# A change to a kernel

A Trainium2 kernel in raw Bass. Each change is traced through the code before it is run; then its result is given, and at the end why.

## The inputs

The reference program's inputs, by name, type and shape:

~~~text
x: float32 [16, 512, 128]
adj: int32 [16, 512, 512]
L0_gnn_W_msg: float32 [128, 128]
L0_gnn_W_upd: float32 [128, 128]
L0_gnn_bias: float32 [128]
L0_ffn_Wq_pk: float32 [128, 1024]
L0_ffn_pk_keys: float32 [2, 128, 8, 64]
L0_ffn_Wq: float32 [128, 1024]
L0_ffn_keys_table: float32 [131072, 128]
L0_ffn_values_table: float32 [131072, 128]
L0_ffn_Wo: float32 [1024, 128]
~~~

## The kernel

This version passes the check below. Parts that the changes do not touch are left out, as marked.

~~~python
from concourse import bass, mybir
from concourse.alu_op_type import AluOpType as ALU
F32 = mybir.dt.float32
BF16 = mybir.dt.bfloat16
U32 = mybir.dt.uint32
I32 = mybir.dt.int32
ACT = mybir.ActivationFunctionType
AX = mybir.AxisListType
P = 128
B, N, D = 16, 512, 128
T = N // P
H = 8
SIDES, NKEYS, DKEY = 2, 128, 64
TOPK = 16
ROWS = NKEYS * NKEYS
GH = H - 1
DENSE = H - 1
SLOTS = GH * T
TOKENS = P // TOPK
GATHERS = P // TOKENS
BANDS = 4
PER_BAND = GATHERS // BANDS
BAND = P // BANDS
HALF_PASSES = NKEYS // 2
PASSES = 2 * HALF_PASSES
CHUNK = 4
KEYS = 2 * CHUNK
CHUNKS = PASSES // CHUNK
ONE = (1, 1, 1, 1, 1)
SIX = (2, 1, 1, 1, 1)
FEW = (1, 1, 0, 0, 0)
NONE = (0, 0, 0, 0, 0)
MIDDLE = [ONE] + [FEW] * 2 + [ONE] * 12 + [FEW] * 2 + [ONE] * 11
ENDING = [SIX] + [FEW] * 2 + [SIX] * 12 + [FEW] * 2 + [SIX] * 2 + [ONE] * 6 + [NONE] * 3
OWN = {15: 0, 16: 1}
LEFT = {1: 2, 2: 3}
OWN_LAST = {15: 0, 16: 1, 25: 2, 26: 3}
PREP = {1: 0, 0: 20}
RUN = [TOPK // (i + 1) for i in range(TOPK)]
START = [sum(RUN[:i]) for i in range(TOPK)]
NCAND = sum(RUN)
GROUPS = []
for _i in range(TOPK):
    if GROUPS and RUN[GROUPS[-1][0]] == RUN[_i]:
        GROUPS[-1][1] += 1
    else:
        GROUPS.append([_i, 1])
PAIRS = [(0, 2), (2, 2)]
FIRST_TILES = [(0, 1), (1, 1), (2, 2)]
LOWEST = -3.4e38
EPS = 1e-5
SCALE = float(D) ** -0.5
def buf(h):
    return 2 if h == GH - 1 else h % 2
def sum_no(h):
    return 2 if h == GH - 1 else h % 2
def got_no(n):
    return n % 3 if n < SLOTS - 1 else 1
def got_back(n):
    return next(d for d in range(1, 6) if got_no((n - d) % SLOTS) == got_no(n))
def attend_no(b, n, left, first, last):
    dense = set(OWN_LAST if last else OWN) | (set() if first else set(LEFT))
    place = n + len([m for m in dense if m < n]) + left
    return place if first else b * (SLOTS + T) + (place - 2)
def program(nc, x, adj, w_msg, w_upd, bias, wqpk_t, keys_t, wq, table, dense, wo, out):
    def sb(name, shape, dt=F32):
        return nc.alloc_sbuf_tensor(name, shape, dt)
    def pb(name):
        return nc.alloc_psum_tensor(name, [P, 512], F32)
    sem = nc.alloc_semaphore
# ... lines 71 to 74 left out
    bias_all = sb("bias_all", [P, D])
    w_sim = sb("w_sim", [P, H * SIDES * NKEYS])
    wq_sb = sb("wq_sb", [P, H * D])
    wo_sb = sb("wo_sb", [P, H, D])
    ident = sb("ident", [P, P])
    ident_b = sb("ident_b", [P, P], BF16)
    mask = sb("mask", [P, N])
    group_of = sb("group_of", [P, GATHERS])
    token_of = sb("token_of", [P, TOKENS])
    in_token = sb("in_token", [P, TOKENS])
    band_mask = sb("band_mask", [P, PER_BAND, BAND])
    iota_i = sb("iota_i", [P, NKEYS], I32)
    iota_f = sb("iota_f", [P, NKEYS])
    x_in = sb("x_in", [P, T, D])
    adj_i = sb("adj_i", [P, T, N], I32)
    adj_f = sb("adj_f", [P, T, N])
    stats = sb("stats", [P, T, 6])
    meanvar = sb("meanvar", [P, T, 2])
    var = sb("var", [P, T])
# ... lines 94 to 97 left out
    xnT = xn[:, :, :].rearrange("p t d -> p (t d)")
    hu = sb("hu", [P, T, 2 * D + 1])
    deg = sb("deg", [P, T])
    degpos = sb("degpos", [P, T])
    x2 = sb("x2", [P, T, D])
    upd = x2
    x2nT = sb("x2nT", [P, N])
    sim = sb("sim", [P, T, SIDES * NKEYS])
    sim_rest = sb("sim_rest", [P, 2 * SIDES, NKEYS])
    top = sb("top", [P, SIDES, T, 2, TOPK])
    top_i = sb("top_i", [P, T, SIDES, TOPK], U32)
    cand_rest = sb("cand_rest", [P, T, NCAND])
    best = sb("best", [P, T, TOPK])
    place = sb("place", [P, T, TOPK], U32)
    onehot = sb("onehot", [P, 2, TOPK, NCAND])
    gap = sb("gap", [P, T, TOPK])
    wsum = sb("wsum", [P, 3, T])
    rows = sb("rows", [P, T * GATHERS], U32)
    spread = sb("spread", [P, T, GATHERS, BAND])
    chosen = sb("chosen", [P, 2, 2, TOPK])
    lifted = sb("lifted", [P, 2, 2, TOKENS, TOPK])
    qT = [sb(f"qT{i}", [P, N]) for i in range(3)]
    got = [sb(f"got{i}", [P, GATHERS, 2 * D]) for i in range(3)]
    kv = sb("kv", [P, T, 2 * D])
    keyT = sb("keyT", [P, N])
    neg = sb("neg", [P, N])
# ... lines 124 to 154 left out
    front_ps = [pb("front_ps0"), pb("front_ps1")]
    comb_ps = pb("comb_ps")
    score_ps = pb("score_ps")
    probT_ps = pb("probT_ps")
    const_ps = pb("const_ps")
    dense_ps = pb("dense_ps")
    wideT_ps = pb("wideT_ps")
    keyT_ps = probT_ps[:, 0:P]
    proj_ps = probT_ps[:, 0:D]
    headT_ps = score_ps[:, 0:P]
    moved_ps = score_ps[:, 256:256 + 4 * GATHERS].rearrange("p (q g) -> p q g", q=4)
    sum_ps = comb_ps[:, 256:512].rearrange("p (i k) -> p i k", i=2)
    iota_ps = const_ps[:, 0:NCAND]
    cand = const_ps[:, 56:56 + 4 * NCAND].rearrange("p (t k c) -> p t k c", t=2, k=2)
    count_ps = const_ps[:, 256:512].rearrange("p (t k) -> p t k", t=2)
    fold_ps = [score_ps, probT_ps]
    gnn_loaded, keys_loaded, heads_loaded = sem("gnn_loaded"), sem("keys_loaded"), sem("heads_loaded")
    x_loaded, adj_loaded, out_stored = sem("x_loaded"), sem("adj_loaded"), sem("out_stored")
    tab_loaded = [sem(f"tab_loaded{i}") for i in range(2)]
    zeroed, consts = sem("zeroed"), sem("consts")
    fold_ready, fold_copied, ones_ready = sem("fold_ready"), sem("fold_copied"), sem("ones_ready")
    x_used, adj_cast = sem("x_used"), sem("adj_cast")
    var_ready, sd_ready = sem("var_ready"), sem("sd_ready")
    xn_ready, xnT_ready, xnT_copied = sem("xn_ready"), sem("xnT_ready"), sem("xnT_copied")
    hu_ready, hu_copied, msg_ready = sem("hu_ready"), sem("hu_copied"), sem("msg_ready")
    q_ready, q_copied = sem("q_ready"), sem("q_copied")
    sim_ready, sim_copied, sim_used = sem("sim_ready"), sem("sim_copied"), sem("sim_used")
    gap_ready, wexp_ready, rows_ready = sem("gap_ready"), sem("wexp_ready"), sem("rows_ready")
    wsum_ready = sem("wsum_ready")
    lifted_ready, moved_ready, spread_ready = sem("lifted_ready"), sem("moved_ready"), sem("spread_ready")
    gathered = [sem(f"gathered{t}") for t in range(T)]
    gathered_end = [sem(f"gathered_end{i}") for i in range(PER_BAND)]
    combined, kv_copied = sem("combined"), sem("kv_copied")
    keyT_ready, keyT_copied = sem("keyT_ready"), sem("keyT_copied")
    scored, neg_ready, prob_ready = sem("scored"), sem("neg_ready"), sem("prob_ready")
    probT_ready, probT_copied = sem("probT_ready"), sem("probT_copied")
    headT_ready, headT_copied = sem("headT_ready"), sem("headT_copied")
    projected, added = sem("projected"), sem("added")
# ... lines 193 to 198 left out
    expo_ready, wide_ready = sem("expo_ready"), sem("wide_ready")
    wideT_ready, wideT_copied = sem("wideT_ready"), sem("wideT_copied")
    dense_done, kv_d_copied = sem("dense_done"), sem("kv_d_copied")
    chain = sem("chain")
    held = sem("held")
    def past(n):
        return max(n, 0) if isinstance(n, int) else n
    def schedule(eng, first, batch):
        first()
        batch(0, first=True)
        with eng.Fori(1, B - 1) as b:
            batch(b)
        batch(B - 1, last=True)
# ... lines 212 to 214 left out
    def _(sp):
        def load_x(b):
            sp.dma_start(x_in[:, :, :], x[b].rearrange("(t p) d -> p t d", p=P)).then_inc(x_loaded, 16)
        def load_adj(b):
            sp.dma_start(adj_i[:, :, :], adj[b].rearrange("(t p) j -> p t j", p=P)).then_inc(adj_loaded, 16)
        def store(b):
            sp.wait_ge(fin_ready, (b + 1) * T)
            sp.dma_start(out[b].rearrange("(t p) d -> p t d", p=P), fin[:, :, :]).then_inc(out_stored, 16)
            sp.wait_ge(out_stored, (b + 1) * 16)
            sp.sem_inc(fin_free, 1)
        def load_chunk(b, c, first=False):
            if not (first and c < 2):
                sp.wait_ge(dense_done, b * PASSES + (c - 1) * CHUNK)
            k = (c % (CHUNKS // 2)) * KEYS
            sp.dma_start(tab[c % 2][:, :, :], dense[:, k:k + KEYS, :]).then_inc(tab_loaded[c % 2], 16)
        def first():
# ... lines 231 to 239 left out
            sp.sem_inc(fin_free, 1)
            sp.wait_ge(fold_copied, SIDES * H // 4)
        def batch(b, first=False, last=False):
            if not last:
# ... lines 244 to 255 left out
    def _(pool):
        pool.memset(ident[:, :], 0.0).then_inc(zeroed, 1)
        pool.memset(mask[:, :], 0.0).then_inc(zeroed, 1)
        pool.iota(iota_i[:, :], pattern=[[1, NKEYS]], base=0, channel_multiplier=0).then_inc(consts, 1)
        pool.wait_ge(zeroed, 2)
        pool.affine_select(out=ident[:, :], in_=ident[:, :], compare_op=ALU.not_equal, fill=1.0, base=0,
# ... lines 262 to 264 left out
        def first():
            pass
        def batch(b, first=False, last=False):
            for n in range(SLOTS):
# ... lines 269 to 275 left out
                for c in range(PER_BAND):
                    for g in range(c, GATHERS, PER_BAND):
                        pool.indirect_dma_start(
                            out=got[got_no(n)][:, g, :], out_offset=None, in_=table,
                            in_offset=bass.IndirectOffsetOnAxis(
                                ap=rows[:, t * GATHERS + g:t * GATHERS + g + 1], axis=0),
                        ).then_inc(gathered_end[c] if last and n == SLOTS - 1 else gathered[t], 16)
        schedule(pool, first, batch)
    @block.tensor
    def _(pe):
        def fold():
            pe.wait_ge(keys_loaded, 2 * 16)
            for g in range(SIDES * H // 4):
# ... lines 289 to 294 left out
                last.then_inc(fold_ready, 1)
            pe.wait_ge(fold_copied, SIDES * H // 4)
        def transpose_xn(m):
            pe.wait_ge(xn_ready, m + 1)
            for t in range(T):
                last = pe.transpose(front_ps[0][:, t * P:(t + 1) * P], xn[:, t, :], ident[:, :])
            last.then_inc(xnT_ready, 1)
        def gnn_hu(b):
            pe.wait_ge(xnT_copied, b * 2 + 1)
            for i in range(2):
                for t in (2 * i, 2 * i + 1):
                    last = pe.matmul(front_ps[1 - i][:, (t % 2) * 2 * D:(t % 2 + 1) * 2 * D],
                                     xnT[:, t * P:(t + 1) * P], w_hu[:, :], start=True, stop=True)
                last.then_inc(hu_ready, 1)
        def gnn_msg(b):
            pe.wait_ge(adj_cast, b + 1)
            pe.wait_ge(hu_copied, b * 2 + 2)
            for i in range(2):
                for t in (2 * i, 2 * i + 1):
                    for j in range(T):
                        last = pe.matmul(front_ps[1 - i][:, (t % 2) * 2 * D:(t % 2) * 2 * D + D + 1],
                                         adj_f[:, j, t * P:(t + 1) * P], hu[:, j, 0:D + 1],
                                         start=(j == 0), stop=(j == T - 1))
                last.then_inc(msg_ready, 1)
        def front(b, h, last=False):
# ... lines 320 to 341 left out
        def front_dense(b, half, f):
            pe.wait_ge(sim_copied, f * 2 + 2)
            pe.wait_ge(xnT_copied, b * 2 + 2)
            for t in (2 * half, 2 * half + 1):
                last = pe.matmul(front_ps[1][:, (t % 2) * 256:(t % 2 + 1) * 256], x2nT[:, t * P:(t + 1) * P],
                                 w_sim[:, DENSE * 256:(DENSE + 1) * 256], start=True, stop=True)
            last.then_inc(sim_d_ready, 1)
        def query_dense(b):
            pe.wait_ge(q_copied, b * GH + 2)
            pe.matmul(front_ps[0][:, :], wq_sb[:, DENSE * D:(DENSE + 1) * D], x2nT[:, :], start=True,
                      stop=True).then_inc(q_d_ready, 1)
        def add_hits(b, half, g):
            m = b * 8 + (half * 4 + g)
            pe.wait_ge(hits_ready, m + 1)
            pe.wait_ge(sum_taken, m)
            for a in range(TOPK):
                mm = pe.matmul(sum_ps[:, g % 2, :], ident_b[:, :], hits[:, a, :], start=(a == 0),
                               stop=(a == TOPK - 1))
            mm.then_inc(sum_ready, 1)
        def move(m, t0, nt):
            pe.wait_ge(lifted_ready, m + (t0 + nt))
            for q in range(2):
                for u in range(nt):
                    mm = pe.matmul(moved_ps[:, 2 * q + u, :], lifted[:, u, q, :, :].rearrange("p e r -> p (e r)"),
                                   group_of[:, :], start=True, stop=True)
            mm.then_inc(moved_ready, nt)
        def turn(b, k):
            m = b * PASSES + k
            pe.wait_ge(wide_ready, m + 1)
            pe.wait_ge(wideT_copied, m)
            for q in range(4):
                mm = pe.transpose(wideT_ps[:, q * P:(q + 1) * P], wide[k % 2][:, q, :], ident[:, :])
            mm.then_inc(wideT_ready, 1)
        def multiply(b, k):
# ... lines 376 to 390 left out
            mm.then_inc(dense_done, 1)
        def passes(b, k0, count, first):
            for k in range(k0, k0 + count):
                if k >= 2:
                    multiply(b, k - 2)
                elif not first:
                    multiply(b - 1, PASSES + k - 2)
                turn(b, k)
            return k0 + count
        def key_transpose(a, t, src, copied, done):
            pe.wait_ge(copied, done)
            pe.wait_ge(added, a)
            pe.transpose(keyT_ps, src[:, t, 0:D], ident[:, :]).then_inc(keyT_ready, 1)
        def scores(a, t, queries, keys):
            pe.wait_ge(keyT_copied, a + 1)
            pe.matmul(score_ps[:, 0:(t + 1) * P], queries[:, t * P:(t + 1) * P], keys[:, 0:(t + 1) * P],
                      start=True, stop=True).then_inc(scored, 1)
        def prob_transpose(a, t):
            pe.wait_ge(prob_ready, a + 1)
            for j in range(t + 1):
                last = pe.transpose(probT_ps[:, j * P:(j + 1) * P], prob[:, j * P:(j + 1) * P], ident[:, :])
            last.then_inc(probT_ready, 1)
        def values(a, t, src):
            pe.wait_ge(probT_copied, a + 1)
            for j in range(t + 1):
                last = pe.matmul(headT_ps, src[:, j, D:2 * D], probT[:, j * P:(j + 1) * P],
                                 start=(j == 0), stop=(j == t))
            last.then_inc(headT_ready, 1)
        def project(a, h):
            pe.wait_ge(headT_copied, a + 1)
            pe.matmul(proj_ps, headT[:, :], wo_sb[:, h, :], start=True, stop=True).then_inc(projected, 1)
# ... lines 422 to 447 left out
        def batch(b, first=False, last=False):
            plan = ENDING if last else MIDDLE
            k = 0
            for n in range(SLOTS):
# ... lines 452 to 454 left out
                if t == 0:
# ... lines 456 to 461 left out
                    if h == GH - 2 and not last:
                        pe.wait_ge(q_copied, b * GH + GH)
                        transpose_xn(b * 2 + 3)
                        front_dense(b + 1, 0, b * GH + (GH - 1))
# ... lines 466 to 471 left out
                if not end:
                    pe.wait_ge(gathered[t], s * (GATHERS * 16) + GATHERS * 16)
                pe.wait_ge(spread_ready, s * T + (T if t >= 2 else 2))
                pe.wait_ge(kv_copied, slot)
                sums = 4 + min(4, max(0, n - PREP[1] - 3)) + (0 if last else min(4, max(0, n - PREP[0] - 3)))
                pe.wait_ge(sum_taken, b * 8 + sums)
# ... lines 478 to 485 left out
                a = attend_no(b, n, 0, first, last)
                k = passes(b, k, w[0], first)
                if n == 11 and not last:
                    pe.wait_ge(q_copied, b * GH + 4)
                    transpose_xn(b * 2 + 2)
                if n == 13 and not last:
                    pe.wait_ge(q_copied, b * GH + 5)
                    gnn_hu(b + 1)
                if n == 14 and not last:
                    gnn_msg(b + 1)
                key_transpose(a, t, kv, kv_copied, slot + 1)
                k = passes(b, k, w[1], first)
                if t == 0:
                    pe.wait_ge(q_copied, s + 1)
                if t == 2 and not (last and h == GH - 1):
                    pe.wait_ge(spread_ready, (s + 1) * T + 2)
                    pe.wait_ge(rows_ready, (s + 1) * T + 2)
                if t == 0:
                    pe.wait_ge(spread_ready, s * T + T)
                    pe.wait_ge(rows_ready, s * T + T)
                scores(a, t, qT[buf(h)], keyT)
                k = passes(b, k, w[2], first)
                k = passes(b, k, w[3], first)
                prob_transpose(a, t)
                k = passes(b, k, w[4], first)
                if PREP[1] + 3 <= n <= PREP[1] + 6:
                    add_hits(b, 1, n - PREP[1] - 3)
                if PREP[0] + 3 <= n <= PREP[0] + 6 and not last:
                    add_hits(b + 1, 0, n - PREP[0] - 3)
                values(a, t, kv)
                project(a, h)
                tile, of = None, b
                if n in (OWN_LAST if last else OWN):
                    tile = (OWN_LAST if last else OWN)[n]
                elif n in LEFT and not first:
                    tile, of = LEFT[n], b - 1
                if tile is not None:
                    a = attend_no(b, n, 1, first, last)
                    key_transpose(a, tile, kv_d, kv_d_copied, of * 4 + (tile // 2 * 2 + 2))
                    if tile == 0:
# ... lines 526 to 534 left out
    def _(act):
        def copy(dst, src, scale=1.0):
            return act.activation(dst, src, ACT.Copy, scale=scale)
        def fold():
            for g in range(SIDES * H // 4):
                act.wait_ge(fold_ready, g + 1)
                copy(w_sim[:, g * 512:(g + 1) * 512], fold_ps[g % 2][:, :]).then_inc(fold_copied, 1)
        def root(m):
            act.wait_ge(var_ready, m + 1)
            act.activation(sd[:, :], var[:, :], ACT.Sqrt).then_inc(sd_ready, 1)
        def gnn_xnT(b):
            act.wait_ge(xnT_ready, b * 2 + 1)
            copy(xnT, front_ps[0][:, :]).then_inc(xnT_copied, 1)
        def gnn_adj(b):
            act.wait_ge(adj_loaded, b * 16 + 16)
            copy(adj_f[:, :, :], adj_i[:, :, :]).then_inc(adj_cast, 1)
        def gnn_hu(b):
            for i in range(2):
                act.wait_ge(hu_ready, b * 2 + i + 1)
                ps = front_ps[1 - i][:, :].rearrange("p (t c) -> p t c", t=2)
                copy(hu[:, 2 * i:2 * i + 2, 0:D], ps[:, :, 0:D])
                copy(hu[:, 2 * i:2 * i + 2, D + 1:], ps[:, :, D:2 * D]).then_inc(hu_copied, 1)
        def gnn_out(b):
            act.wait_ge(xnT_ready, b * 2 + 2)
            copy(x2nT[:, :], front_ps[0][:, :]).then_inc(xnT_copied, 1)
        def front(b, h):
            f = b * GH + h
            for i in range(2):
                act.wait_ge(sim_ready, f * 2 + i + 1)
                act.wait_ge(sim_used, past(f * T + (2 * i - 2)))
                copy(sim[:, 2 * i:2 * i + 2, :], front_ps[i][:, :]).then_inc(sim_copied, 1)
            act.wait_ge(q_ready, f + 1)
            copy(qT[buf(h)][:, :], front_ps[0][:, :], scale=SCALE).then_inc(q_copied, 1)
        def front_dense(b, half):
            act.wait_ge(sim_d_ready, b * 2 + (half + 1))
            copy(sim_d[:, 2 * half:2 * half + 2, :], front_ps[1][:, :]).then_inc(sim_d_copied, 1)
        def query_dense(b):
            act.wait_ge(q_d_ready, b + 1)
            copy(qT_d[:, :], front_ps[0][:, :], scale=SCALE).then_inc(q_d_copied, 1)
        def weights(m, t, nt):
            act.wait_ge(gap_ready, m + (t + nt))
            act.activation(chosen[:, 0:nt, 1, :], gap[:, t:t + nt, :], ACT.Exp).then_inc(wexp_ready, nt)
        def weights_dense(b, half):
            act.wait_ge(gap_d_ready, b * 2 + (half + 1))
            act.activation(wexp_d[:, :, :], gap_d[:, :, :], ACT.Exp).then_inc(wexp_d_ready, 1)
        def raise_(b, k):
            m = b * PASSES + k
            half = k // HALF_PASSES
            if k % HALF_PASSES == 0:
                act.wait_ge(shift_ready, b * 2 + (half + 1))
            act.wait_ge(wide_ready, past(m - 1))
            for u in range(2):
                for v in range(2):
                    key = (2 * k + u) % NKEYS
                    last = act.activation(expo[k % 2][:, 2 * u + v, :], sim_d[:, 2 * half + v, 0:NKEYS], ACT.Exp,
                                          bias=shift1[:, 2 * half + v, key:key + 1])
            last.then_inc(expo_ready, 1)
        def take_wideT(b, k):
            m = b * PASSES + k
            act.wait_ge(wideT_ready, m + 1)
            act.wait_ge(dense_done, past(m - 1))
            copy(wideT[k % 2][:, :], wideT_ps[:, :]).then_inc(wideT_copied, 1)
        def take_dense(b, half):
            act.wait_ge(dense_done, b * PASSES + (half + 1) * HALF_PASSES)
            act.wait_ge(z_ready, b * 2 + (half + 1))
            for v in range(2):
                t = 2 * half + v
                copy(kv_d[:, t, :], dense_ps[:, v * 2 * D:(v + 1) * 2 * D],
                     scale=z_inv[:, t:t + 1]).then_inc(kv_d_copied, 1)
        def passes(b, k0, count, first, last):
            for k in range(k0, k0 + count):
                if k == HALF_PASSES + 2:
                    take_dense(b, 0)
                if k == 2 and not first:
                    take_dense(b - 1, 1)
                if k:
                    take_wideT(b, k - 1)
                elif not first:
                    take_wideT(b - 1, PASSES - 1)
                if k + 2 < PASSES:
                    raise_(b, k + 2)
                elif not last:
                    raise_(b + 1, k + 2 - PASSES)
            return k0 + count
        def take_keyT(a, t, keys):
            act.wait_ge(keyT_ready, a + 1)
            copy(keys[:, t * P:(t + 1) * P], keyT_ps).then_inc(keyT_copied, 1)
        def exponent(a, t):
            act.wait_ge(neg_ready, a + 1)
            act.activation(prob[:, 0:(t + 1) * P], neg[:, 0:(t + 1) * P], ACT.Exp, bias=neg_max[:, :],
                           scale=-1.0, accum_out=prob_sum[:, :]).then_inc(prob_ready, 1)
        def take_probT(a, t):
            act.wait_ge(probT_ready, a + 1)
            copy(probT[:, 0:(t + 1) * P], probT_ps[:, 0:(t + 1) * P]).then_inc(probT_copied, 1)
        def take_headT(a):
            act.wait_ge(headT_ready, a + 1)
            copy(headT[:, :], headT_ps).then_inc(headT_copied, 1)
        def first():
            root(0)
# ... lines 634 to 647 left out
        def batch(b, first=False, last=False):
            plan = ENDING if last else MIDDLE
            k = 0
            for n in range(SLOTS):
# ... lines 652 to 666 left out
                if last and n == SLOTS - 3:
                    take_wideT(b, PASSES - 1)
                    take_dense(b, 1)
                half, of_d, o = None, b, n - PREP[1]
                if o <= 6:
                    half = 1
                elif n >= PREP[0] and not last:
                    half, of_d, o = 0, b + 1, n - PREP[0]
                a = attend_no(b, n, 0, first, last)
                k = passes(b, k, w[0], first, last)
                act.wait_ge(combined, slot + 1)
                act.wait_ge(wsum_ready, s * T + (T if t >= 2 else 2))
                copy(kv[:, t, :], comb_ps[:, 0:2 * D], scale=wsum[:, sum_no(h), t:t + 1]).then_inc(kv_copied, 1)
                k = passes(b, k, w[1], first, last)
                take_keyT(a, t, keyT)
                if n == 9 and not last:
                    root(b * 2 + 2)
                if n == 11 and not last:
                    gnn_xnT(b + 1)
                if n == 12 and not last:
                    gnn_adj(b + 1)
                if n == 13 and not last:
                    gnn_hu(b + 1)
                if n == 17 and not last:
                    root(b * 2 + 3)
                k = passes(b, k, w[2], first, last)
                if t in (1, 3) and not (last and h == GH - 1):
                    weights((s + 1) * T, *PAIRS[t // 2])
                if half is not None and o == 2:
                    weights_dense(of_d, half)
                exponent(a, t)
                k = passes(b, k, w[3], first, last)
                take_probT(a, t)
                k = passes(b, k, w[4], first, last)
                take_headT(a)
                tile = None
                if n in (OWN_LAST if last else OWN):
                    tile = (OWN_LAST if last else OWN)[n]
                elif n in LEFT and not first:
                    tile = LEFT[n]
                if tile is not None:
                    a = attend_no(b, n, 1, first, last)
                    take_keyT(a, tile, keyT_d)
                    exponent(a, tile)
                    take_probT(a, tile)
# ... lines 712 to 714 left out
    def _(dve):
        count = [0]
        def link(instruction):
            instruction.then_inc(chain, 1)
            count[0] += 1
            return count[0]
        def after(n):
            dve.wait_ge(chain, n)
        def restart():
            after(count[0])
            dve.sem_clear(chain)
            count[0] = 0
        def setup():
            dve.wait_ge(consts, 3)
            link(dve.tensor_reduce(token_of[:, :], ident[:, :].rearrange("p (e r) -> p e r", r=TOPK), AX.X, ALU.add))
            link(dve.tensor_reduce(group_of[:, :], ident[:, :].rearrange("p (g e) -> p g e", e=TOKENS), AX.X, ALU.add))
            link(dve.tensor_reduce(in_token[:, :], ident[:, :].rearrange("p (g e) -> p e g", e=TOKENS), AX.X, ALU.add))
            link(dve.tensor_copy(ident_b[:, :], ident[:, :]))
            link(dve.tensor_copy(iota_f[:, :], iota_i[:, :]))
            c = link(dve.memset(band_mask[:, :, :], 0.0))
            after(c)
            for i in range(PER_BAND):
                link(dve.tensor_copy(band_mask[:, i, i * TOKENS:(i + 1) * TOKENS], token_of[:, :]))
            for u in range(2):
                link(dve.tensor_scalar(put[:, u, 1, :], iota_f[:, 0:TOPK], -1.0, float(TOPK), ALU.mult, ALU.add))
            link(dve.tensor_copy(iota_ps, iota_i[:, 0:NCAND]))
            after(link(dve.memset(hu[:, :, D:D + 1], 1.0)))
            dve.sem_inc(ones_ready, 1)
            restart()
        def norm_stats(src):
            for t in range(T):
                a = link(dve.bn_stats(stats[:, t, :], src[:, t, :]))
            for t in range(T):
                after(a - T + 1 + t)
                c = link(dve.bn_aggr(meanvar[:, t, :], stats[:, t, :]))
            after(c)
            dve.tensor_scalar(var[:, :], meanvar[:, :, 1], EPS, None, ALU.add).then_inc(var_ready, 1)
        def norm_scale(src, m):
            dve.wait_ge(sd_ready, m + 1)
# ... lines 754 to 764 left out
        def gnn_in(b):
            dve.wait_ge(x_loaded, b * 16 + 16)
            dve.sem_inc(held, 1)
            norm_stats(x_in)
        def gnn_msg(b, first_batch=False):
            for i in range(2):
                dve.wait_ge(msg_ready, b * 2 + i + 1)
                dve.sem_inc(held, 1)
                ps = front_ps[1 - i][:, :].rearrange("p (t c) -> p t c", t=2)
                d, g = deg[:, 2 * i:2 * i + 2], degpos[:, 2 * i:2 * i + 2]
                a = link(dve.tensor_scalar(d, ps[:, :, D], 1.0, None, ALU.max))
                c = link(dve.tensor_scalar(g, ps[:, :, D], 0.0, None, ALU.is_gt))
                after(a)
                after(link(dve.reciprocal(d, d)))
                after(link(dve.tensor_tensor(d, d, g, ALU.mult)))
                for t in (2 * i, 2 * i + 1):
                    a = link(dve.scalar_tensor_tensor(upd[:, t, :], ps[:, t % 2, 0:D], deg[:, t:t + 1],
                                                      hu[:, t, D + 1:], ALU.mult, ALU.add))
            after(a)
            after(link(dve.tensor_tensor(upd[:, :, :], upd[:, :, :],
                                         bias_all[:, :].unsqueeze(1).broadcast_to([P, T, D]), ALU.add)))
            after(link(dve.scalar_tensor_tensor(x2[:, :, :], upd[:, :, :], 0.0, x_in[:, :, :], ALU.max, ALU.add)))
            dve.sem_inc(x_used, 1)
            if first_batch:
                link(dve.tensor_copy(acc[:, :, :], x2[:, :, :]))
                norm_stats(x2)
        def top_sixteen(phase, lanes):
            for src, left, v, ix in lanes:
                if phase:
                    after(count[0] - len(lanes) + 1)
                if phase == 0:
                    link(dve.max(v[:, 0:8], src))
                if phase == 1:
                    link(dve.max_index(ix[:, 0:8], v[:, 0:8], src))
                if phase == 2:
                    link(dve.match_replace(left, v[:, 0:8], src, LOWEST))
                if phase == 3:
                    link(dve.max(v[:, 8:16], left))
                if phase == 4:
                    link(dve.max_index(ix[:, 8:16], v[:, 8:16], left))
        def rank(f, t0, nt, phase):
            if phase == 0:
                dve.wait_ge(sim_copied, f * 2 + (t0 // 2 + 1))
                dve.sem_inc(held, 1)
            top_sixteen(phase, [(sim[:, t0 + u, p * NKEYS:(p + 1) * NKEYS], sim_rest[:, 2 * u + p, :],
                                 top[:, p, t0 + u, 0, :], top_i[:, t0 + u, p, :])
                                for u in range(nt) for p in range(SIDES)])
            if phase == 4:
                after(count[0])
                dve.sem_inc(sim_used, nt)
        def rank_dense(b, half, phase):
            if phase == 0:
                dve.wait_ge(sim_d_copied, b * 2 + (half + 1))
                dve.sem_inc(held, 1)
            top_sixteen(phase, [(sim_d[:, 2 * half + u, p * NKEYS:(p + 1) * NKEYS], sim_rest[:, 2 * u + p, :],
                                 top_v_d[:, u, p, :], top_i_d[:, u, p, :])
                                for u in range(2) for p in range(SIDES)])
            if phase == 4:
                after(count[0])
        def pair_up(dst, side0, side1, nt):
            for g, n in GROUPS:
                w = RUN[g]
                o = dst[:, :, START[g]:START[g] + n * w].rearrange("p t (a w) -> p t a w", a=n)
                link(dve.tensor_tensor(o, side0[:, :, g:g + n].unsqueeze(3).broadcast_to([P, nt, n, w]),
                                       side1[:, :, 0:w].unsqueeze(2).broadcast_to([P, nt, n, w]), ALU.add))
        def pairs_of(t0, nt):
            these = slice(t0, t0 + nt)
            link(dve.tensor_copy(top[:, 0, these, 1, :], top_i[:, these, 0, :]))
            after(link(dve.tensor_scalar(top[:, 1, these, 1, :], top_i[:, these, 1, :], float(NKEYS), None, ALU.mult)))
            pair_up(cand[:, 0:nt, :, :].rearrange("p t k c -> p (t k) c"),
                    top[:, 0, these, :, :].rearrange("p t k a -> p (t k) a"),
                    top[:, 1, these, :, :].rearrange("p t k a -> p (t k) a"), 2 * nt)
            after(count[0])
        def best_of(t0, nt):
            these = slice(t0, t0 + nt)
            for phase in range(5):
                top_sixteen(phase, [(cand[:, t - t0, 0, :], cand_rest[:, t, :], best[:, t, :], place[:, t, :])
                                    for t in range(t0, t0 + nt)])
            dve.tensor_tensor(gap[:, these, :], best[:, these, :], best[:, these, 0:1].broadcast_to([P, nt, TOPK]),
                              ALU.subtract).then_inc(gap_ready, nt)
            after(count[0])
        def one_hot(t0, nt):
            m = nt * TOPK
            after(link(dve.tensor_tensor(
                onehot[:, 0:nt, :, :].rearrange("p t k c -> p (t k) c"),
                place[:, t0:t0 + nt, :].rearrange("p t k -> p (t k)").unsqueeze(2).broadcast_to([P, m, NCAND]),
                iota_ps.unsqueeze(1).broadcast_to([P, m, NCAND]), ALU.is_equal)))
        def hot_rows(nt):
            hot = onehot[:, 0:nt, :, :]
            after(link(dve.tensor_tensor(hot, hot,
                                         cand[:, 0:nt, 1, :].unsqueeze(2).broadcast_to([P, nt, TOPK, NCAND]),
                                         ALU.mult)))
        def sum_rows(nt):
            link(dve.tensor_reduce(chosen[:, 0:nt, 0, :], onehot[:, 0:nt, :, :], AX.X, ALU.add))
        def lift(m, t0, nt, h):
            these = slice(t0, t0 + nt)
            dve.wait_ge(wexp_ready, m + (t0 + nt))
            dve.sem_inc(held, 1)
            after(count[0])
            dve.tensor_tensor(lifted[:, 0:nt, :, :, :].rearrange("p u q e r -> p (u q) e r"),
                              in_token[:, :].unsqueeze(1).unsqueeze(3).broadcast_to([P, 2 * nt, TOKENS, TOPK]),
                              chosen[:, 0:nt, :, :].rearrange("p u q r -> p (u q) r").unsqueeze(2).broadcast_to(
                                  [P, 2 * nt, TOKENS, TOPK]), ALU.mult).then_inc(lifted_ready, nt)
            after(link(dve.tensor_reduce(wsum[:, sum_no(h), these], chosen[:, 0:nt, 1, :], AX.X, ALU.add)))
            dve.reciprocal(wsum[:, sum_no(h), these], wsum[:, sum_no(h), these]).then_inc(wsum_ready, nt)
        def take_moved(m, t0, nt, h):
            dve.wait_ge(moved_ready, m + (t0 + nt))
            dve.sem_inc(held, 1)
            dve.tensor_scalar(rows[:, t0 * GATHERS:(t0 + nt) * GATHERS].rearrange("p (u g) -> p u g", u=nt),
                              moved_ps[:, 0:nt, :], float(h * ROWS), None, ALU.add).then_inc(rows_ready, nt)
            dve.tensor_tensor(
                spread[:, t0:t0 + nt, :, :].rearrange("p t (j c) m -> p (t j) c m", j=BANDS),
                band_mask[:, :, :].unsqueeze(1).broadcast_to([P, nt * BANDS, PER_BAND, BAND]),
                moved_ps[:, 2:2 + nt, :].rearrange("p u (j c) -> p (u j) c", j=BANDS).unsqueeze(3).broadcast_to(
                    [P, nt * BANDS, PER_BAND, BAND]), ALU.mult).then_inc(spread_ready, nt)
        def pairs_dense(b):
            link(dve.tensor_copy(top_f_d[:, :, :, :], top_i_d[:, :, :, :]))
            pair_up(cand_d, top_v_d[:, :, 0, :], top_v_d[:, :, 1, :], 2)
            after(count[0])
        def best_dense(half, part):
            for u in range(2):
                v = best_d[:, u, :]
                if part == 0:
                    after(link(dve.max(v[:, 0:8], cand_d[:, u, :])))
                    link(dve.match_replace(rest_d[:, u, :], v[:, 0:8], cand_d[:, u, :], LOWEST))
                if part == 1:
                    after(link(dve.max(v[:, 8:16], rest_d[:, u, :])))
                    link(dve.match_replace(left_d[:, u, :], v[:, 8:16], rest_d[:, u, :], LOWEST))
            after(count[0])
            if part == 1:
                dve.tensor_tensor(gap_d[:, :, :], best_d[:, :, :], best_d[:, :, 0:1].broadcast_to([P, 2, TOPK]),
                                  ALU.subtract).then_inc(gap_d_ready, 1)
                for u in range(2):
                    a = link(dve.tensor_scalar(shift1[:, 2 * half + u, :], sim_d[:, 2 * half + u, NKEYS:],
                                               best_d[:, u, 0:1], None, ALU.subtract))
                after(a)
                dve.sem_inc(shift_ready, 1)
# ... lines 902 to 920 left out
        def norm_dense(b, half):
            these = slice(2 * half, 2 * half + 2)
            dve.wait_ge(wexp_d_ready, b * 2 + (half + 1))
            dve.sem_inc(held, 1)
            after(link(dve.tensor_reduce(z_inv[:, these], wexp_d[:, :, :], AX.X, ALU.add)))
            after(link(dve.reciprocal(z_inv[:, these], z_inv[:, these])))
            dve.sem_inc(z_ready, 1)
        def take_sum(b, half, g):
            u, side = g // 2, 1 - g % 2
            dve.wait_ge(sum_ready, b * 8 + (half * 4 + g + 1))
            dve.sem_inc(held, 1)
            if side:
                a = link(dve.tensor_scalar(rank1[:, 2 * half + u, :], sum_ps[:, g % 2, :], -1.0, float(TOPK),
                                           ALU.mult, ALU.add))
            else:
                a = link(dve.tensor_copy(count_sb[:, u, :], sum_ps[:, g % 2, :]))
            after(a)
            dve.sem_inc(sum_taken, 1)
        def weigh(b, k):
            m = b * PASSES + k
            half = k // HALF_PASSES
            if k % HALF_PASSES == 0:
                after(link(dve.tensor_copy(count_ps, count_sb[:, :, :])))
            dve.wait_ge(expo_ready, m + 1)
            dve.wait_ge(wideT_ready, past(m - 1))
            for u in range(2):
                for v in range(2):
                    key = (2 * k + u) % NKEYS
                    last = dve.scalar_tensor_tensor(
                        wide[k % 2][:, 2 * u + v, :], count_ps[:, v, :], rank1[:, 2 * half + v, key:key + 1],
                        expo[k % 2][:, 2 * u + v, :], ALU.is_gt, ALU.mult)
            last.then_inc(wide_ready, 1)
        def passes(b, k0, count_, last):
            for k in range(k0, k0 + count_):
                if k + 1 < PASSES:
                    weigh(b, k + 1)
                elif not last:
                    weigh(b + 1, 0)
            return k0 + count_
        def negate(a, t):
            dve.wait_ge(scored, a + 1)
            dve.sem_inc(held, 1)
            n = (t + 1) * P
            dve.tensor_tensor_reduce(out=neg[:, 0:n], in0=score_ps[:, 0:n], in1=mask[:, N - n:N], scale=-1.0,
                                     scalar=-LOWEST, op0=ALU.add, op1=ALU.min,
                                     accum_out=neg_max[:, :]).then_inc(neg_ready, 1)
        def add(a, t, b, finish, renew):
            dve.wait_ge(prob_ready, a + 1)
            dve.sem_inc(held, 1)
# ... lines 970 to 982 left out
        def first():
# ... lines 984 to 987 left out
            norm_scale(x2, 1)
            for t, nt in FIRST_TILES:
                for phase in range(5):
                    rank(0, t, nt, phase)
                pairs_of(t, nt)
                best_of(t, nt)
                one_hot(t, nt)
                hot_rows(nt)
                sum_rows(nt)
                lift(0, t, nt, 0)
                take_moved(0, t, nt, 0)
            for phase in range(5):
                rank_dense(0, 0, phase)
            pairs_dense(0)
            best_dense(0, 0)
            best_dense(0, 1)
            count_dense()
            norm_dense(0, 0)
            for g in range(4):
# ... lines 1007 to 1011 left out
        def batch(b, first=False, last=False):
            plan = ENDING if last else MIDDLE
            k = 0
            for n in range(SLOTS):
# ... lines 1016 to 1026 left out
                def hit_part(part):
                    if half is not None and 3 <= o <= 6:
                        hit(of_d, half, o - 3, part)
                a = attend_no(b, n, 0, first, last)
                k = passes(b, k, w[0], last)
                hit_part(0)
                if more and t % 2 == 0:
                    rank(s + 1, t0, nt, 0)
                    rank(s + 1, t0, nt, 1)
                if more and t % 2 == 1:
                    pairs_of(t0, nt)
                if half is not None and o == 1:
                    rank_dense(of_d, half, 3)
                if half is not None and o == 2:
                    best_dense(half, 0)
                k = passes(b, k, w[1], last)
                hit_part(1)
                if more and t % 2 == 0:
                    rank(s + 1, t0, nt, 2)
                if more and t % 2 == 1:
                    best_of(t0, nt)
                if half is not None and o == 1:
                    rank_dense(of_d, half, 4)
                if half is not None and o == 2:
                    best_dense(half, 1)
                if n == 8 and not last:
# ... lines 1053 to 1074 left out
                if n == 18 and not last:
                    norm_scale(x2, b * 2 + 3)
                k = passes(b, k, w[3], last)
                hit_part(3)
                if more and t % 2 == 0:
                    rank(s + 1, t0, nt, 4)
                if more and t % 2 == 1:
                    hot_rows(nt)
                if half is not None and o == 0:
                    rank_dense(of_d, half, 1)
                k = passes(b, k, w[4], last)
                if more and t % 2 == 1:
                    sum_rows(nt)
                    lift(m, t0, nt, h + 1 if h < GH - 1 else 0)
                if half is not None and o == 0:
                    rank_dense(of_d, half, 2)
                if half is not None and 3 <= o <= 6:
                    take_sum(of_d, half, o - 3)
                final = h == GH - 1 and (last or t < 2)
                add(a, t, b, final, final and not last)
                tile, of = None, b
                if n in (OWN_LAST if last else OWN):
                    tile = (OWN_LAST if last else OWN)[n]
                elif n in LEFT and not first:
                    tile, of = LEFT[n], b - 1
                if tile is not None:
                    a = attend_no(b, n, 1, first, last)
                    negate(a, tile)
# ... lines 1103 to 1111 left out
def kernel(x, adj, L0_gnn_W_msg, L0_gnn_W_upd, L0_gnn_bias, L0_ffn_Wq_pk, L0_ffn_pk_keys, L0_ffn_Wq,
# ... lines 1113 to 1130 left out
    args = [nc.dram_tensor(f"in_{n}", a.shape, mybir.dt.from_np(a.dtype), kind="ExternalInput").ap()
            for n, a in arrays.items()]
    out = nc.dram_tensor("out", (B, N, D), F32, kind="ExternalOutput").ap()
# ... lines 1134 to 1137 left out
~~~

## The check

Each version is built for the chip and then run in the instruction-level simulator with its race detector on. The run must end, and the outputs must be finite and agree with the reference within bounds. A version can fail by a data race, a semaphore race, a deadlock, NaN or inf, wrong values, a read of memory that it has not written, or a refusal by the build. The simulator fills memory that was never written with NaN and refuses most reads of bytes that still belong to an earlier tile. The race detector takes semaphore waits and drains, with what follows from them, as order. Queue order serves between TensorE's matmuls and transposes, except in the row-tile case below; on another engine it does not order a compute instruction's write after an earlier compute instruction's read, whatever the distance. It also counts as data races, when nothing orders them, two engines on one PSUM bank and 32-partition quadrant, reads included; two matmuls from different row tiles of one tiling mode into one bank and quadrant; and two Pool instructions in which different Q7 cores both read or both write the same 16 partitions, the cores being counted from each operand's start partition. A wait on an engine's compute instruction covers its earlier compute instructions. Most reads of SBUF or PSUM bytes last written under another tensor's name are refused, padding included.

## Change 1, to the kernel above

~~~diff
--- before.py
+++ after.py
@@ -52,8 +52,6 @@
 SCALE = float(D) ** -0.5
 def buf(h):
     return 2 if h == GH - 1 else h % 2
-def sum_no(h):
-    return 2 if h == GH - 1 else h % 2
 def got_no(n):
     return n % 3 if n < SLOTS - 1 else 1
 def got_back(n):
@@ -81,7 +79,6 @@
     mask = sb("mask", [P, N])
     group_of = sb("group_of", [P, GATHERS])
     token_of = sb("token_of", [P, TOKENS])
-    in_token = sb("in_token", [P, TOKENS])
     band_mask = sb("band_mask", [P, PER_BAND, BAND])
     iota_i = sb("iota_i", [P, NKEYS], I32)
     iota_f = sb("iota_f", [P, NKEYS])
@@ -104,14 +101,17 @@
     x2nT = sb("x2nT", [P, N])
     sim = sb("sim", [P, T, SIDES * NKEYS])
     sim_rest = sb("sim_rest", [P, 2 * SIDES, NKEYS])
-    top = sb("top", [P, SIDES, T, 2, TOPK])
+    top_v = sb("top_v", [P, T, SIDES, TOPK])
     top_i = sb("top_i", [P, T, SIDES, TOPK], U32)
+    top_f = sb("top_f", [P, T, SIDES, TOPK])
+    cand = sb("cand", [P, T, NCAND])
     cand_rest = sb("cand_rest", [P, T, NCAND])
     best = sb("best", [P, T, TOPK])
     place = sb("place", [P, T, TOPK], U32)
     onehot = sb("onehot", [P, 2, TOPK, NCAND])
     gap = sb("gap", [P, T, TOPK])
-    wsum = sb("wsum", [P, 3, T])
+    wexp = sb("wexp", [P, T, TOPK])
+    wsum = sb("wsum", [P, T])
     rows = sb("rows", [P, T * GATHERS], U32)
     spread = sb("spread", [P, T, GATHERS, BAND])
     chosen = sb("chosen", [P, 2, 2, TOPK])
@@ -164,8 +164,9 @@
     headT_ps = score_ps[:, 0:P]
     moved_ps = score_ps[:, 256:256 + 4 * GATHERS].rearrange("p (q g) -> p q g", q=4)
     sum_ps = comb_ps[:, 256:512].rearrange("p (i k) -> p i k", i=2)
-    iota_ps = const_ps[:, 0:NCAND]
-    cand = const_ps[:, 56:56 + 4 * NCAND].rearrange("p (t k c) -> p t k c", t=2, k=2)
+    in_token_ps = const_ps[:, 0:TOKENS]
+    iota_ps = const_ps[:, 16:16 + NCAND]
+    cand_row = const_ps[:, 128:128 + 2 * NCAND].rearrange("p (t c) -> p t c", t=2)
     count_ps = const_ps[:, 256:512].rearrange("p (t k) -> p t k", t=2)
     fold_ps = [score_ps, probT_ps]
     gnn_loaded, keys_loaded, heads_loaded = sem("gnn_loaded"), sem("keys_loaded"), sem("heads_loaded")
@@ -180,7 +181,6 @@
     q_ready, q_copied = sem("q_ready"), sem("q_copied")
     sim_ready, sim_copied, sim_used = sem("sim_ready"), sem("sim_copied"), sem("sim_used")
     gap_ready, wexp_ready, rows_ready = sem("gap_ready"), sem("wexp_ready"), sem("rows_ready")
-    wsum_ready = sem("wsum_ready")
     lifted_ready, moved_ready, spread_ready = sem("lifted_ready"), sem("moved_ready"), sem("spread_ready")
     gathered = [sem(f"gathered{t}") for t in range(T)]
     gathered_end = [sem(f"gathered_end{i}") for i in range(PER_BAND)]
@@ -494,7 +494,6 @@
                 if n == 14 and not last:
                     gnn_msg(b + 1)
                 key_transpose(a, t, kv, kv_copied, slot + 1)
-                k = passes(b, k, w[1], first)
                 if t == 0:
                     pe.wait_ge(q_copied, s + 1)
                 if t == 2 and not (last and h == GH - 1):
@@ -513,6 +512,7 @@
                 if PREP[0] + 3 <= n <= PREP[0] + 6 and not last:
                     add_hits(b + 1, 0, n - PREP[0] - 3)
                 values(a, t, kv)
+                k = passes(b, k, w[1], first)
                 project(a, h)
                 tile, of = None, b
                 if n in (OWN_LAST if last else OWN):
@@ -573,7 +573,7 @@
             copy(qT_d[:, :], front_ps[0][:, :], scale=SCALE).then_inc(q_d_copied, 1)
         def weights(m, t, nt):
             act.wait_ge(gap_ready, m + (t + nt))
-            act.activation(chosen[:, 0:nt, 1, :], gap[:, t:t + nt, :], ACT.Exp).then_inc(wexp_ready, nt)
+            act.activation(wexp[:, t:t + nt, :], gap[:, t:t + nt, :], ACT.Exp).then_inc(wexp_ready, nt)
         def weights_dense(b, half):
             act.wait_ge(gap_d_ready, b * 2 + (half + 1))
             act.activation(wexp_d[:, :, :], gap_d[:, :, :], ACT.Exp).then_inc(wexp_d_ready, 1)
@@ -675,9 +675,7 @@
                 a = attend_no(b, n, 0, first, last)
                 k = passes(b, k, w[0], first, last)
                 act.wait_ge(combined, slot + 1)
-                act.wait_ge(wsum_ready, s * T + (T if t >= 2 else 2))
-                copy(kv[:, t, :], comb_ps[:, 0:2 * D], scale=wsum[:, sum_no(h), t:t + 1]).then_inc(kv_copied, 1)
-                k = passes(b, k, w[1], first, last)
+                copy(kv[:, t, :], comb_ps[:, 0:2 * D]).then_inc(kv_copied, 1)
                 take_keyT(a, t, keyT)
                 if n == 9 and not last:
                     root(b * 2 + 2)
@@ -699,6 +697,7 @@
                 take_probT(a, t)
                 k = passes(b, k, w[4], first, last)
                 take_headT(a)
+                k = passes(b, k, w[1], first, last)
                 tile = None
                 if n in (OWN_LAST if last else OWN):
                     tile = (OWN_LAST if last else OWN)[n]
@@ -728,7 +727,7 @@
             dve.wait_ge(consts, 3)
             link(dve.tensor_reduce(token_of[:, :], ident[:, :].rearrange("p (e r) -> p e r", r=TOPK), AX.X, ALU.add))
             link(dve.tensor_reduce(group_of[:, :], ident[:, :].rearrange("p (g e) -> p g e", e=TOKENS), AX.X, ALU.add))
-            link(dve.tensor_reduce(in_token[:, :], ident[:, :].rearrange("p (g e) -> p e g", e=TOKENS), AX.X, ALU.add))
+            link(dve.tensor_reduce(in_token_ps, ident[:, :].rearrange("p (g e) -> p e g", e=TOKENS), AX.X, ALU.add))
             link(dve.tensor_copy(ident_b[:, :], ident[:, :]))
             link(dve.tensor_copy(iota_f[:, :], iota_i[:, :]))
             c = link(dve.memset(band_mask[:, :, :], 0.0))
@@ -807,7 +806,7 @@
                 dve.wait_ge(sim_copied, f * 2 + (t0 // 2 + 1))
                 dve.sem_inc(held, 1)
             top_sixteen(phase, [(sim[:, t0 + u, p * NKEYS:(p + 1) * NKEYS], sim_rest[:, 2 * u + p, :],
-                                 top[:, p, t0 + u, 0, :], top_i[:, t0 + u, p, :])
+                                 top_v[:, t0 + u, p, :], top_i[:, t0 + u, p, :])
                                 for u in range(nt) for p in range(SIDES)])
             if phase == 4:
                 after(count[0])
@@ -829,16 +828,16 @@
                                        side1[:, :, 0:w].unsqueeze(2).broadcast_to([P, nt, n, w]), ALU.add))
         def pairs_of(t0, nt):
             these = slice(t0, t0 + nt)
-            link(dve.tensor_copy(top[:, 0, these, 1, :], top_i[:, these, 0, :]))
-            after(link(dve.tensor_scalar(top[:, 1, these, 1, :], top_i[:, these, 1, :], float(NKEYS), None, ALU.mult)))
-            pair_up(cand[:, 0:nt, :, :].rearrange("p t k c -> p (t k) c"),
-                    top[:, 0, these, :, :].rearrange("p t k a -> p (t k) a"),
-                    top[:, 1, these, :, :].rearrange("p t k a -> p (t k) a"), 2 * nt)
+            link(dve.tensor_copy(top_f[:, these, 0, :], top_i[:, these, 0, :]))
+            c = link(dve.tensor_scalar(top_f[:, these, 1, :], top_i[:, these, 1, :], float(NKEYS), None, ALU.mult))
+            pair_up(cand[:, these, :], top_v[:, these, 0, :], top_v[:, these, 1, :], nt)
+            after(c)
+            pair_up(cand_row[:, 0:nt, :], top_f[:, these, 0, :], top_f[:, these, 1, :], nt)
             after(count[0])
         def best_of(t0, nt):
             these = slice(t0, t0 + nt)
             for phase in range(5):
-                top_sixteen(phase, [(cand[:, t - t0, 0, :], cand_rest[:, t, :], best[:, t, :], place[:, t, :])
+                top_sixteen(phase, [(cand[:, t, :], cand_rest[:, t, :], best[:, t, :], place[:, t, :])
                                     for t in range(t0, t0 + nt)])
             dve.tensor_tensor(gap[:, these, :], best[:, these, :], best[:, these, 0:1].broadcast_to([P, nt, TOPK]),
                               ALU.subtract).then_inc(gap_ready, nt)
@@ -852,21 +851,22 @@
         def hot_rows(nt):
             hot = onehot[:, 0:nt, :, :]
             after(link(dve.tensor_tensor(hot, hot,
-                                         cand[:, 0:nt, 1, :].unsqueeze(2).broadcast_to([P, nt, TOPK, NCAND]),
+                                         cand_row[:, 0:nt, :].unsqueeze(2).broadcast_to([P, nt, TOPK, NCAND]),
                                          ALU.mult)))
         def sum_rows(nt):
             link(dve.tensor_reduce(chosen[:, 0:nt, 0, :], onehot[:, 0:nt, :, :], AX.X, ALU.add))
-        def lift(m, t0, nt, h):
+        def lift(m, t0, nt):
             these = slice(t0, t0 + nt)
             dve.wait_ge(wexp_ready, m + (t0 + nt))
             dve.sem_inc(held, 1)
-            after(count[0])
+            after(link(dve.tensor_reduce(wsum[:, these], wexp[:, these, :], AX.X, ALU.add)))
+            after(link(dve.reciprocal(wsum[:, these], wsum[:, these])))
+            after(link(dve.tensor_tensor(chosen[:, 0:nt, 1, :], wexp[:, these, :],
+                                         wsum[:, these].unsqueeze(2).broadcast_to([P, nt, TOPK]), ALU.mult)))
             dve.tensor_tensor(lifted[:, 0:nt, :, :, :].rearrange("p u q e r -> p (u q) e r"),
-                              in_token[:, :].unsqueeze(1).unsqueeze(3).broadcast_to([P, 2 * nt, TOKENS, TOPK]),
+                              in_token_ps.unsqueeze(1).unsqueeze(3).broadcast_to([P, 2 * nt, TOKENS, TOPK]),
                               chosen[:, 0:nt, :, :].rearrange("p u q r -> p (u q) r").unsqueeze(2).broadcast_to(
                                   [P, 2 * nt, TOKENS, TOPK]), ALU.mult).then_inc(lifted_ready, nt)
-            after(link(dve.tensor_reduce(wsum[:, sum_no(h), these], chosen[:, 0:nt, 1, :], AX.X, ALU.add)))
-            dve.reciprocal(wsum[:, sum_no(h), these], wsum[:, sum_no(h), these]).then_inc(wsum_ready, nt)
         def take_moved(m, t0, nt, h):
             dve.wait_ge(moved_ready, m + (t0 + nt))
             dve.sem_inc(held, 1)
@@ -940,6 +940,7 @@
             m = b * PASSES + k
             half = k // HALF_PASSES
             if k % HALF_PASSES == 0:
+                dve.wait_ge(wide_ready, m)
                 after(link(dve.tensor_copy(count_ps, count_sb[:, :, :])))
             dve.wait_ge(expo_ready, m + 1)
             dve.wait_ge(wideT_ready, past(m - 1))
@@ -994,7 +995,7 @@
                 one_hot(t, nt)
                 hot_rows(nt)
                 sum_rows(nt)
-                lift(0, t, nt, 0)
+                lift(0, t, nt)
                 take_moved(0, t, nt, 0)
             for phase in range(5):
                 rank_dense(0, 0, phase)
@@ -1039,7 +1040,6 @@
                     rank_dense(of_d, half, 3)
                 if half is not None and o == 2:
                     best_dense(half, 0)
-                k = passes(b, k, w[1], last)
                 hit_part(1)
                 if more and t % 2 == 0:
                     rank(s + 1, t0, nt, 2)
@@ -1083,9 +1083,10 @@
                 if half is not None and o == 0:
                     rank_dense(of_d, half, 1)
                 k = passes(b, k, w[4], last)
+                k = passes(b, k, w[1], last)
                 if more and t % 2 == 1:
                     sum_rows(nt)
-                    lift(m, t0, nt, h + 1 if h < GH - 1 else 0)
+                    lift(m, t0, nt)
                 if half is not None and o == 0:
                     rank_dense(of_d, half, 2)
                 if half is not None and 3 <= o <= 6:
~~~

### Trace

1. Hunks in order.
- `sum_no` and `in_token` are removed.
- `top` becomes `top_v` and `top_f`, `cand` moves to SBUF, `wexp` is new, and `wsum` shrinks to [P, T].
- In the `const_ps` bank, `in_token_ps`, `iota_ps` and `cand_row` get new columns beside `count_ps`.
- `wsum_ready` is removed.
- PE: `passes(w[1])` moves from after `key_transpose` to after `values`.
- ACT: `weights` writes `wexp`, the kv copy loses its wait and scale, and `w[1]` moves after `take_headT`.
- DVE: `setup` writes `in_token_ps`, and `rank` writes `top_v`. `pairs_of`, `best_of`, `hot_rows` and `lift` use the new names.
- DVE: `weigh` gains a `wide_ready` wait, and `w[1]` moves after `w[4]`.

2. Columns of `const_ps`. RUN is 16, 8, 5, 4, 3, 2, 2, 2 and eight ones, so NCAND = 50. `in_token_ps` is 0..7, `iota_ps` 16..65, `cand_row` 128..227 and `count_ps` 256..511. These are disjoint, in one 2 KiB bank. Every printed use is on DVE, so no other engine meets it there.

3. Operand rules. The Trainium skill's PSUM page allows one PSUM tensor input per Vector instruction and 4-byte writes. `one_hot` takes `place` (SBUF) and `iota_ps`. `hot_rows` takes `hot` and `cand_row`, `lift` takes `in_token_ps` and `chosen`, and `weigh` takes `count_ps` with `expo`. Each has one PSUM stream. The writes are F32. All operands start at partition 0, so differing start quadrants do not arise.

4. Is each new name written before it is read? `in_token_ps` and `iota_ps` are written in `setup`, which ends in `restart()` with `after(count[0])`. `top_v` gets 0:8 in phase 0 and 8:16 in phase 3, and phase 4 ends with `after(count[0])`. `top_f` has two linked writes, and `after(c)` precedes the pair-up that reads them. `cand` and `cand_row` are filled by GROUPS over all 50 columns, then `after(count[0])`. For FIRST_TILES (0,1), (1,1) and (2,2), `cand[:, these]` is read back as `cand[:, t]`, and `cand_row[:, 0:nt]` as 0:nt. The indices agree.

5. Is the arithmetic kept? Row = i0 + 128·i1, as before. Formerly raw exponentials went through `lifted`, and the kv copy scaled by 1/sum. Now `chosen[:, 0:nt, 1, :]` is `wexp` times 1/`wsum`, so the spread weights arrive normalised and the plain copy is right. The factor is applied once.

6. `wexp` across engines. ACT writes t:t+nt after `gap_ready` m+(t+nt), and DVE reads it after `wexp_ready` of the same number. Can the next head's ACT write overtake the DVE reads? Its `gap_ready` increment comes from a later `best_of`, and a wait on an engine's compute instruction covers its earlier compute instructions. The order exists.

7. DVE hazards inside `lift`. The reduce, the reciprocal and the multiply are each waited for by `after(link(...))`. The first wait also covers `sum_rows`, which was linked before it. The final `lifted` write follows the waited multiply. Could the next `sum_rows` overwrite `chosen` while `lifted` is still reading it? `take_moved` waits `moved_ready`, which PE raises after `lifted_ready`, in `first()` at once. In `batch` the next `pairs_of` and `best_of` also carry chain waits. PE's earlier reads of `lifted` are closed by the same `moved_ready`.

8. What did the removed `wsum_ready` wait order? It guarded only ACT's read of `wsum`. ACT no longer reads `wsum`; PE's combine still waits `spread_ready`.

9. Pass counts. All three engines now use w0, w2, w3, w4, w1. MIDDLE totals 5+4+60+4+55 = 128 and ENDING 6+4+72+4+12+30+0 = 128. The k order is therefore the same on every engine.

10. Does the moved pass deadlock? Take n = 3 in MIDDLE, where k starts at 9: w0=9, w2=10, w3=11, w4=12, w1=13.
- DVE at k=13 runs `weigh(14)`. It needs `expo_ready` 15, from ACT's `raise_(14)` at k=12, and `wideT_ready` 13, from PE's `turn(12)` at w4.
- ACT's `take_wideT(12)` needs `wideT_ready` 13 and `dense_done` 11, the latter from `multiply(10)` at PE's k=12.
- ACT's `raise_(15)` needs `wide_ready` 14, from `weigh(13)` at DVE's w4.
- PE's `turn(13)` needs `wide_ready` 14 and `wideT_copied` 13, from ACT's w1. ACT reaches w1 after `take_headT`, whose `headT_ready` is raised by `values`, before PE's w1.

`project` then needs `headT_copied`, which ACT issues before its own w1. No cycle forms.

11. Sums and hits. `add_hits` sits before PE's w1, and its `hits_ready` comes from DVE work ahead of w4. DVE takes the sum after w1, before `add`, and PE's `add_hits` is already issued by then. The next combine waits `sum_taken`: at n=4 the formula gives 4+1. The `comb_ps` bank stays guarded, and `key_transpose` waits `kv_copied` slot+1 before any `add_hits`.

12. Half boundary, MIDDLE. Slot n=13 runs k = 59..63, so `weigh(63)` falls in w4 and `weigh(64)` in w1, now adjacent. Does the copy into `count_ps` overwrite columns that `weigh(63)` still reads? The new `dve.wait_ge(wide_ready, m)` with m = b·128+64 needs exactly the increments of weighs through 63, and covers all their instructions. The copy itself is waited for before the new reads. In ENDING k=63 closes n=11, with the same result. At m=0 the wait is trivially met. At n=27, k=127, `weigh(b+1, 0)` waits (b+1)·128, which is also reached. DVE alone raises this semaphore, so no foreign increment can meet the wait.

13. `take_dense(b, 0)` falls at k=66. In MIDDLE n=14 that is w3, and in ENDING n=12 it is w2. PE's `multiply(63)` is at k=65, earlier on both. In MIDDLE the intervening `exponent` needs `scored`, issued by PE before w2. `take_dense(b-1, 1)` at k=2 is n=0, w3 in MIDDLE and w2 in ENDING, before LEFT tile 2 at n=1. The last `turn(127)` is in n=24, and ACT takes it at n=25.

14. Neighbours left by moving DVE's w1. `rank` phases 1 and 2 now stand closer, and phase 2 starts with `after(count[0] - 3)`. PREP[1]=0 puts `rank_dense` phases 3 and 4 at n=1, an odd slot, so `sim_rest` is not shared with `rank` in that slot. `best_dense` part 0 ends in `after(count[0])` before part 1. The body of `hit` is left out. Between its parts 0 and 1 stand `rank` or `pairs_of`, which wait on the chain whenever `more` holds.

15. PSUM neighbours of PE's moved pass. It writes `wideT_ps` and, by its users, `dense_ps`, while ACT may read `headT_ps` in `score_ps`: different banks. `scores` keeps its explicit `spread_ready` and `rows_ready` waits at t=0 and t=2, which guard DVE's `moved_ps` reads. `proj_ps` is still guarded by `probT_copied` and `added`.

16. SBUF growth: top_v 512 + top_f 512 + cand 800 + wexp 256, less top 1024, in_token 32 and wsum 32, is +992 bytes. The total cannot be formed from the printed lines, and the growth is small.

17. Weighing. No printed place fails. The riskiest new access is the `count_ps` copy directly behind a weigh that reads the same columns, and `dve.wait_ge(wide_ready, m)` closes it. Residual doubt lies in the omitted bodies of `hit` and `multiply`. The forecast is a pass.

Verdict before the run: it passes the check (chance of passing: 88 in 100).

### Result

The version passed the check. It also gave the right result on a Trainium2 chip.

## Why change 1 passed

A near version failed with a data race:

~~~text
RaceCondition: Single-core race (core 0)
WRITE(const_ps) without proper synchronization with prior op READ(const_ps) which is DVE instruction #1150, but this WRITE is only synchronized with DVE instructions through #1147.
Prior Instruction I-20717 : DVE TensorScalarPtr out=[dt.float32@wide1_set+256:[[512, 128], [1, 128]]] in=[dt.float32@const_ps_set+256:[[512, 128], [1, 128]], dt.float32@rank1_set+127:[[512, 128], [1, 1]], dt.float32@expo1_set+256:[[512, 128], [1, 128]]] op0=AluOpType.is_gt reverse0=False op1=AluOpType.mult reverse1=False apply_transpose=False is_tensor_scalar_addr=False is_scalar_tensor_tensor=True is_tensor_tensor_scan=False negate_second_output=False 
[cut]
~~~

From that version to this one:

~~~diff
--- before.py
+++ after.py
@@ -941,4 +941,5 @@
             half = k // HALF_PASSES
             if k % HALF_PASSES == 0:
+                dve.wait_ge(wide_ready, m)
                 after(link(dve.tensor_copy(count_ps, count_sb[:, :, :])))
             dve.wait_ge(expo_ready, m + 1)
~~~

The place most likely to break is the half boundary in `weigh`. With w[1] moved behind w[4] on DVE, `weigh(b, 63)` and `weigh(b, 64)` run back to back. The second begins by overwriting `count_ps`, which the first still reads. Formerly w[1] ran early. By the printed order, pass k=62, which runs `weigh(b, 63)`, fell in w[3] and pass k=63, which runs `weigh(b, 64)`, in w[4], and `hot_rows(nt)` or a `rank` phase with its chain waits stood between them (which one depends on unprinted lines).

`dve.wait_ge(wide_ready, m)` now keeps it right. In batch 0, m = 64, and the fourth multiply of `weigh(b, 63)` raises `wide_ready` to 64. By the check's text, a wait on an engine's compute instruction covers its earlier compute instructions, while queue order outside TensorE does not order a compute instruction's write after an earlier compute instruction's read.

The near version lacks only that line. Its message names a read of `const_ps_set+256` with `rank1_set+127`, writing `wide1_set+256`. That is half 0, v = 0, u = 1 and key 127, so k = 63, the third of its four multiplies. The WRITE is synchronized only through #1147, short of #1150. The message as shown does not print the writing instruction. Of the printed instructions after `setup` only the `count_ps` copy writes those columns, and the next one after k = 63 is that of `weigh(b, 64)`, the copy that the added wait precedes.

The trace in hindsight. Step 12 decided it: it put `weigh(63)` in w[4] and `weigh(64)` in w[1] at n=13 (n=11 in ENDING), saw the two weighs become adjacent, and closed the overwrite with the new wait. The near version's message confirms that pair. Recounted: 128 passes in both plans, 50 candidates, columns 0..7, 16..65, 128..227 and 256..511, and +992 bytes all hold. The result settles the doubt that steps 14 and 17 left open over unprinted bodies for the simulator, and the separate chip run gave the right result. Step 14 rested partly on left-out lines: the body of `hit`, and the lines that set `t` and `more`. Step 16 could not form the SBUF total, and the build accepted it.

To carry over. When work is moved so that two Vector steps become adjacent, check whether the second overwrites a buffer that the first only reads, and find the semaphore wait or explicit drain that covers the last of those reads, because this check does not take queue order for it.
